# A change to a kernel

A Trainium2 kernel in Tile for eight cores. Each change is traced through the code before it is run; then its result is given, and at the end why.

## The kernel

This version passes the check below. Parts that the changes do not touch are left out, as marked.

~~~python
import numpy as np
from concourse import mybir
from concourse.kernels.custom_comms.operand import DstId, remote_transfer
from concourse.libnrt import PhysicalAddress, get_dma_mask_from_physical, logical_to_physical_core_id
BF = mybir.dt.bfloat16
F32 = mybir.dt.float32
ALU = mybir.AluOpType
ACTF = mybir.ActivationFunctionType
AX = mybir.AxisListType
GROUP = [list(range(8))]
P = 128
NT = 4
D = 256
LK = 77
HEADS = 16
LEVELS = 5
T = 32
EPS = 1e-5
def input_shard_spec():
    b = ("core_a", "core_b")
    return {
        "x": (b, "hbm", None),
        "ctx_768": (b, None, None),
        "L1_ffn_w_gate": ("hbm", None, None),
        "L1_ffn_w_up": ("hbm", None, None),
        "L1_ffn_w_down": ("hbm", None, None),
    }
def _route(arm, rank):
    lg = arm.logical
    src = logical_to_physical_core_id(lg, arm.node_id_4, trn_type="TRN2")
    dst = logical_to_physical_core_id(lg - lg % 8 + rank, arm.node_id_4, trn_type="TRN2")
    pa = PhysicalAddress.from_phys(dst)
    mask = get_dma_mask_from_physical(src, dst)
    return DstId(rid=pa.rid, pnc=pa.pnc), [e for e in range(16) if mask >> e & 1]
def _mask(engines):
    return sum(1 << e for e in engines)
def kernel(tc, ins, outs):
    nc = tc.nc
    V, A, G, PE = nc.vector, nc.scalar, nc.gpsimd, nc.tensor
    def full(k):
        t = ins[k]
        return t[tuple(slice(None) for _ in t.shape)]
# ... lines 43 to 50 left out
    ):
        def psA():
            return pa_pool.tile([P, 2, 512], F32, name="psa")
        def psB(dtype=F32):
            return pb_pool.tile([P, 512 if dtype == F32 else 1024], dtype, name="psb", tag="psb")
        xb = ap.tile([P, NT, D], BF, name="xb")
        nc.sync.dma_start(out=xb[:], in_=full("x").flatten_outer_dims().rearrange("(n p) d -> p n d", p=P))
        ctx = ap.tile([LK, 192], BF, name="ctx")
        A.dma_start(out=ctx[:], in_=full("ctx_768").flatten_outer_dims())
        def load_c(k, n, eng):
            t = wp.tile([P, 2, n], BF, name=k)
            eng.dma_start(out=t[:, 0, :], in_=ins[k][0:128, :])
            eng.dma_start(out=t[:64, 1, :], in_=ins[k][128:192, :])
            return t
        wk0 = load_c("L0_xattn_Wk", 256, A)
        bqk = cp.tile([P, 2, 2], BF, name="bqk")
# ... lines 67 to 69 left out
        wq0T = wp.tile([P, 2, D], BF, name="wq0T")
        nc.sync.dma_start_transpose(out=wq0T[:], in_=full("L0_xattn_Wq"))
        xT = ap.tile([P, 2, 512], BF, name="xT")
        nc.sync.dma_start_transpose(out=xT[:], in_=full("x").flatten_outer_dims())
        wv0 = load_c("L0_xattn_Wv", 256, A)
        bv = cp.tile([1, D], BF, name="bv")
        G.dma_start(out=bv[:], in_=full("L0_xattn_bv").unsqueeze(0))
        gin = cp.tile([P, 4], BF, name="gin")
        G.dma_start(out=gin[:, 0:2], in_=full("g_xattn").partition_broadcast(P))
        G.dma_start(out=gin[:, 2:4], in_=full("g_ffn").partition_broadcast(P))
        gws = cp.tile([8, 2, D], BF, name="gws")
        G.dma_start(out=gws[:, 0, :], in_=full("L0_ffn_gate_w"))
        G.dma_start(out=gws[:, 1, :], in_=full("L1_ffn_gate_w"))
        bo = cp.tile([1, D], BF, name="bo")
        G.dma_start(out=bo[:], in_=full("L1_xattn_bo").unsqueeze(0))
        def wbuf(shape, name):
            return bp.tile(shape, BF, name=name, tag="wbuf")
        w1T, w3T, w2T = [], [], []
        for e in range(8):
            if e % 2 == 0:
                a1 = wbuf([P, 2, 2, 512], f"w1T{e}")
                a3 = wbuf([P, 2, 2, 512], f"w3T{e}")
                a2 = wbuf([P, 2, 4, D], f"w2T{e}")
# ... lines 93 to 95 left out
            nc.sync.dma_start_transpose(out=w1T[e], in_=ins["L0_ffn_w1"][e])
            nc.sync.dma_start_transpose(out=w3T[e], in_=ins["L0_ffn_w3"][e])
            nc.sync.dma_start_transpose(out=w2T[e], in_=ins["L0_ffn_w2"][e])
        wk1 = load_c("L1_xattn_Wk", 1024, nc.sync)
        wv1 = load_c("L1_xattn_Wv", 1024, nc.sync)
        wq1T = wp.tile([P, 8, D], BF, name="wq1T")
        nc.sync.dma_start_transpose(out=wq1T[:], in_=full("L1_xattn_Wq"))
        wo1 = wp.tile([P, 8, D], BF, name="wo1")
        nc.sync.dma_start(out=wo1[:], in_=full("L1_xattn_Wo").rearrange("(t p) d -> p t d", p=P))
        wgT = [wbuf([P, 2, 1024], f"wgT{e}") for e in range(4)]
        wuT = [wbuf([P, 2, 1024], f"wuT{e}") for e in range(4)]
        wdT = [wbuf([P, 8, D], f"wdT{e}") for e in range(4)]
        for e in range(4):
# ... lines 109 to 111 left out
        identf = cp.tile([P, P], F32, name="identf")
        G.memset(identf[:], 0.0)
        G.affine_select(out=identf[:], in_=identf[:], compare_op=ALU.not_equal, fill=1.0,
                        base=0, pattern=[[-1, P]], channel_multiplier=1)
        ident = cp.tile([P, P], BF, name="ident")
        V.tensor_copy(out=ident[:], in_=identf[:])
        ones = cp.tile([P, P], BF, name="ones")
        V.memset(ones[:], 1.0)
        onesm = cp.tile([P, P], F32, name="onesm")
        V.memset(onesm[:], 1.0 / D)
        tri = cp.tile([P, P], BF, name="tri")
        G.affine_select(out=tri[:], in_=ones[:], compare_op=ALU.is_gt, fill=0.0,
                        base=0, pattern=[[1, P]], channel_multiplier=-1)
        iota256 = cp.tile([P, D], F32, name="iota256")
        G.iota(iota256[:], pattern=[[1, D]], base=0, channel_multiplier=0, allow_small_or_imprecise_dtypes=True)
        iob = cp.tile([P, D], BF, name="iob")
        V.tensor_copy(out=iob[:], in_=iota256[:])
        mhalf = cp.tile([P, NT], F32, name="mhalf")
        V.memset(mhalf[:], -0.5)
        tg = cp.tile([P, 4], F32, name="tg")
        A.activation(out=tg[:], in_=gin[:], func=ACTF.Tanh)
        def rstd_of(mv):
            ve = kp.tile([P, NT], F32, name="ve")
            G.tensor_scalar(out=ve[:], in0=mv[:, :, 1], scalar1=EPS, scalar2=None, op0=ALU.add)
            rs = kp.tile([P, NT], F32, name="rstd")
            G.tensor_tensor(out=rs[:], in0=ve[:], in1=mhalf[:], op=ALU.pow)
            return rs
        def stats(src):
            st = kp.tile([P, NT, 6], F32, name="bnst")
            mv = kp.tile([P, NT, 2], F32, name="bnmv")
            for i in range(NT):
                V.bn_stats(out=st[:, i, :], in_=src[:, i, :])
                V.bn_aggr(out=mv[:, i, :], in_=st[:, i, :])
            return mv, rstd_of(mv)
        ctxT = ap.tile([P, 2, LK], BF, name="ctxT")
        pt = psB(BF)
        PE.transpose(out=pt[:, 0:LK], in_=ctx[:, 0:128], identity=ident[:LK, :LK])
        PE.transpose(out=pt[:64, 128:128 + LK], in_=ctx[:, 128:192], identity=ident[:LK, :LK])
        V.tensor_copy(out=ctxT[:, 0, :], in_=pt[:, 0:LK])
        V.tensor_copy(out=ctxT[:64, 1, :], in_=pt[:64, 128:128 + LK])
        CK = ((0, 128), (1, 64))
# ... lines 153 to 157 left out
        kf = ap.tile([P, 2, LK], F32, name="kf")
        khl = ap.tile([P, 2, 2, LK], BF, name="khl")
# ... lines 160 to 162 left out
        V.tensor_copy(out=khl[:, 0], in_=kf[:])
        V.tensor_tensor(out=khl[:, 1], in0=kf[:], in1=khl[:, 0], op=ALU.subtract)
        bqr = ap.tile([P, 2, P], BF, name="bqr")
# ... lines 166 to 173 left out
        bbc = ap.tile([P, LK], F32, name="bbc")
        V.tensor_copy(out=bbc[:], in_=pb[:, 0:LK])
# ... lines 176 to 183 left out
        Af = ap.tile([P, 2, LK], F32, name="Af")
        V.tensor_copy(out=Af[:], in_=pA[:, 0:256].rearrange("p (t k) -> p t k", t=2)[:, :, 0:LK])
# ... lines 186 to 188 left out
        Ac = ap.tile([P, 2, LK], F32, name="Ac")
        V.tensor_tensor(out=Ac[:], in0=Af[:], in1=pm[:, 0:LK].unsqueeze(1).to_broadcast([P, 2, LK]), op=ALU.subtract)
        Ahl = ap.tile([P, 2, 2, LK], BF, name="Ahl")
        V.tensor_copy(out=Ahl[:, 0], in_=Ac[:])
        V.tensor_tensor(out=Ahl[:, 1], in0=Ac[:], in1=Ahl[:, 0], op=ALU.subtract)
# ... lines 194 to 197 left out
        vf = ap.tile([LK, D], F32, name="vf")
        A.copy(out=vf[:], in_=pv[:LK, 0:D])
        _, rstd0 = stats(xb)
        pS = psB()
        for i in range(NT):
            n = 0
# ... lines 204 to 208 left out
        lg = ap.tile([P, NT, LK], F32, name="lg")
# ... lines 210 to 212 left out
        nmx = kp.tile([P, NT], F32, name="nmx")
        V.tensor_reduce(out=nmx[:], in_=lg[:], axis=AX.X, op=ALU.max, negate=True)
        ex = ap.tile([P, NT, LK], F32, name="ex")
        sm = kp.tile([P, NT], F32, name="sm")
        for i in range(NT):
            A.activation(out=ex[:, i, :], in_=lg[:, i, :], func=ACTF.Exp, bias=nmx[:, i:i + 1], accum_out=sm[:, i:i + 1])
        rs = kp.tile([P, NT], F32, name="rs")
        V.reciprocal(out=rs[:], in_=sm[:])
        V.tensor_scalar(out=rs[:], in0=rs[:], scalar1=tg[:, 0:1], scalar2=None, op0=ALU.mult)
        pe_ = psB()
        for i in range(NT):
            PE.transpose(out=pe_[:LK, i * 128:(i + 1) * 128], in_=ex[:, i, :], identity=identf[:])
        eT = ap.tile([LK, 512], F32, name="eT")
        V.tensor_copy(out=eT[:], in_=pe_[:LK, :])
        acc = ap.tile([P, NT, D], F32, name="acc")
        for j in range(2):
            po = psB()
            for i in (2 * j, 2 * j + 1):
                o = po[:, (i % 2) * D:(i % 2 + 1) * D]
                PE.matmul(o, lhsT=eT[:, i * 128:(i + 1) * 128], rhs=vf[:], start=True, stop=True)
                V.scalar_tensor_tensor(out=acc[:, i, :], in0=o, scalar=rs[:, i:i + 1], in1=xb[:, i, :],
                                       op0=ALU.mult, op1=ALU.add)
        gwT = cp.tile([P, 2, 2, 8], F32, name="gwT")
        pt = psB(BF)
        for l in range(2):
            for dt in range(2):
                PE.transpose(out=pt[:, (l * 2 + dt) * 8:(l * 2 + dt + 1) * 8], in_=gws[:, l, dt * 128:(dt + 1) * 128],
                             identity=ident[:8, :8])
        V.tensor_copy(out=gwT[:].rearrange("p l t e -> p (l t e)"), in_=pt[:, 0:32])
        def normalize(mv, rstd, src, dst, dst_b=None):
            for i in range(NT):
                V.tensor_scalar(out=dst[:, i, :], in0=src[:, i, :], scalar1=mv[:, i, 0:1], scalar2=rstd[:, i:i + 1],
                                op0=ALU.subtract, op1=ALU.mult)
                if dst_b is not None:
                    A.copy(out=dst_b[:, i, :], in_=dst[:, i, :])
        def transpose_f32(src, dst_b, dst_f):
            for i in range(NT):
                p = psB()
                for dt in range(2):
                    PE.transpose(out=p[:, dt * 128:(dt + 1) * 128], in_=src[:, i, dt * 128:(dt + 1) * 128],
                                 identity=identf[:])
                pr = p[:, 0:256].rearrange("p (t k) -> p t k", t=2)
                if dst_b is not None:
                    A.copy(out=dst_b[:, :, i * 128:(i + 1) * 128], in_=pr)
                if dst_f is not None:
                    V.tensor_copy(out=dst_f[:, :, i * 128:(i + 1) * 128], in_=pr)
        def gate_logits(xnTf, l):
            p = psB()
            for i in range(NT):
                for dt in range(2):
                    PE.matmul(p[:, i * 8:(i + 1) * 8], lhsT=xnTf[:, dt, i * 128:(i + 1) * 128], rhs=gwT[:, l, dt, :],
                              start=dt == 0, stop=dt == 1)
            return p
        xn = ap.tile([P, NT, D], F32, name="xn", tag="f4", bufs=3)
        xnTf = ap.tile([P, 2, 512], F32, name="xnTf", tag="f4", bufs=3)
        xnT = ap.tile([P, 2, 512], BF, name="xnT")
# ... lines 269 to 272 left out
        gl = ap.tile([P, NT, 8], F32, name="gl")
        V.tensor_copy(out=gl[:].rearrange("p n e -> p (n e)"), in_=pg[:, 0:32])
        m8 = ap.tile([P, NT, 8], F32, name="m8")
        i8 = ap.tile([P, NT, 8], mybir.dt.uint32, name="i8")
# ... lines 277 to 279 left out
        i8f = ap.tile([P, NT, 2], F32, name="i8f")
        V.tensor_copy(out=i8f[:], in_=i8[:, :, 0:2])
        d12 = kp.tile([P, NT], F32, name="d12")
        V.tensor_tensor(out=d12[:], in0=m8[:, :, 1], in1=m8[:, :, 0], op=ALU.subtract)
        e12 = kp.tile([P, NT], F32, name="e12")
        A.activation(out=e12[:], in_=d12[:], func=ACTF.Exp)
        den = kp.tile([P, NT], F32, name="den")
        V.tensor_scalar(out=den[:], in0=e12[:], scalar1=1.0, scalar2=None, op0=ALU.add)
        wt = ap.tile([P, 2, NT], F32, name="wt")
        V.reciprocal(out=wt[:, 0, :], in_=den[:])
        V.tensor_scalar(out=wt[:, 0, :], in0=wt[:, 0, :], scalar1=tg[:, 2:3], scalar2=None, op0=ALU.mult)
        V.tensor_tensor(out=wt[:, 1, :], in0=wt[:, 0, :], in1=e12[:], op=ALU.mult)
        io8 = iota256[:, 0:8].unsqueeze(1).to_broadcast([P, NT, 8])
        wg = ap.tile([P, NT, 8], F32, name="wg")
        oh = [kp.tile([P, NT, 8], F32, name=f"oh{k}") for k in range(2)]
# ... lines 295 to 297 left out
        V.tensor_tensor(out=wg[:], in0=oh[0][:], in1=oh[1][:], op=ALU.add)
        for e in range(8):
            h = kp.tile([P, 4, 512], BF, name="h0", tag="t4", bufs=4)
            for f in range(4):
# ... lines 302 to 308 left out
                s = kp.tile([P, 512], BF, name="s0")
                A.activation(out=s[:], in_=pp[:, 0, :], func=ACTF.Silu)
                V.tensor_tensor(out=h[:, f, :], in0=pp[:, 1, :], in1=s[:], op=ALU.mult)
            for j in range(2):
                po = psB()
                for i in (2 * j, 2 * j + 1):
                    o = po[:, (i % 2) * D:(i % 2 + 1) * D]
                    for f in range(4):
                        PE.matmul(o, lhsT=h[:, f, i * 128:(i + 1) * 128], rhs=w2T[e][:, f, :], start=f == 0, stop=f == 3)
                    V.scalar_tensor_tensor(out=acc[:, i, :], in0=o, scalar=wg[:, i, e:e + 1], in1=acc[:, i, :],
                                           op0=ALU.mult, op1=ALU.add)
        kT1 = ap.tile([P, 8, LK], BF, name="kT1")
        vT1 = ap.tile([P, 8, LK], BF, name="vT1")
        for wsrc, dst in ((wk1, kT1), (wv1, vT1)):
            for q in range(2):
                p = psB()
                for t in range(4):
                    it = q * 4 + t
                    for c, n in CK:
                        PE.matmul(p[:, t * 128:t * 128 + LK], lhsT=wsrc[:n, c, it * 128:(it + 1) * 128], rhs=ctxT[:n, c, :],
                                  start=c == 0, stop=c == 1)
                A.copy(out=dst[:, q * 4:(q + 1) * 4, :], in_=p[:].rearrange("p (t k) -> p t k", t=4)[:, :, 0:LK])
        A1 = ap.tile([P, 2, HEADS, LK], BF, name="A1")
        for dt in range(2):
            for q in range(4):
                for par in range(2):
                    p = psB()
                    for t in range(2):
                        hh = q * 4 + t * 2 + par
                        lo = par * 64
                        PE.matmul(p[:, t * 128:t * 128 + LK], lhsT=wq1T[lo:lo + 64, hh // 2, dt * 128:(dt + 1) * 128],
                                  rhs=kT1[lo:lo + 64, hh // 2, :], start=True, stop=True)
                    A.mul(out=A1[:, dt, :, :].rearrange("p (q t r) k -> p q r t k", q=4, t=2)[:, q, par],
                          in_=p[:, 0:256].rearrange("p (t k) -> p t k", t=2)[:, :, 0:LK], mul=0.125)
        vo_d = nc.dram_tensor("vo_scratch", [HEADS, LK, D], BF)
        vo77 = [wbuf([LK, 8, D], f"vo77{u}") for u in range(2)]
        for q in range(4):
            for par in range(2):
                p = psB()
                for t in range(2):
                    hh = q * 4 + t * 2 + par
                    lo = par * 64
                    PE.matmul(p[:LK, t * D:(t + 1) * D], lhsT=vT1[lo:lo + 64, hh // 2, :], rhs=wo1[lo:lo + 64, hh // 2, :],
                              start=True, stop=True)
                A.copy(out=vo77[q // 2][:].rearrange("k (q t r) d -> k q r t d", q=2, t=2)[:, q % 2, par],
                       in_=p[:LK, :].rearrange("p (t d) -> p t d", t=2))
        for u in range(2):
            A.dma_start(out=vo_d[u * 8:(u + 1) * 8, :, :].rearrange("h k d -> k h d"), in_=vo77[u][:])
        JT = 10
        JL = HEADS * LK - 9 * 128
        vo = ap.tile([P, JT, D], BF, name="vo")
        vflat = vo_d[:, :, :].rearrange("h k d -> (h k) d")
        A.dma_start(out=vo[:, 0:9, :], in_=vflat[0:1152, :].rearrange("(t p) d -> p t d", p=P))
        A.dma_start(out=vo[:JL, 9, :], in_=vflat[1152:1232, :])
        mv, rstd = stats(acc)
        xn2 = ap.tile([P, NT, D], BF, name="xn2")
        normalize(mv, rstd, acc, xn2)
        xn2T = ap.tile([P, 2, 512], BF, name="xn2T")
# ... lines 367 to 372 left out
        for i in range(NT):
            at = kp.tile([P, HEADS, LK], BF, name="at")
            for u in range(2):
# ... lines 376 to 382 left out
                mx = kp.tile([P, 8], F32, name="mx")
                V.tensor_reduce(out=mx[:].rearrange("p (b h) -> p b h", b=2), in_=sv, axis=AX.X, op=ALU.max)
                df = kp.tile([P, 8, LK], F32, name="df")
# ... lines 386 to 388 left out
                ee = kp.tile([P, 8, LK], BF, name="ee")
                A.activation(out=ee[:], in_=df[:], func=ACTF.Exp)
                s1 = kp.tile([P, 8], F32, name="s1")
# ... lines 392 to 396 left out
            aT = kp.tile([P, JT, P], BF, name="aT")
# ... lines 398 to 417 left out
        xn3 = ap.tile([P, NT, D], F32, name="xn3", tag="f4", bufs=3)
        xn3b = ap.tile([P, NT, D], BF, name="xn3b")
        normalize(mv, rstd, acc, xn3, xn3b)
        xn3T = ap.tile([P, 2, 512], F32, name="xn3T", tag="f4", bufs=3)
# ... lines 422 to 424 left out
        mx = kp.tile([P, NT], F32, name="mx1")
        V.tensor_reduce(out=mx[:], in_=pgv, axis=AX.X, op=ALU.max)
        ge = ap.tile([P, NT, 8], F32, name="ge")
        V.tensor_tensor(out=ge[:], in0=pgv, in1=mx[:].unsqueeze(2).to_broadcast([P, NT, 8]), op=ALU.subtract)
        A.activation(out=ge[:], in_=ge[:], func=ACTF.Exp)
        sm = kp.tile([P, NT], F32, name="sm1")
        V.tensor_reduce(out=sm[:], in_=ge[:], axis=AX.X, op=ALU.add)
        V.reciprocal(out=sm[:], in_=sm[:])
        aff = ap.tile([P, 2, NT, 4], F32, name="aff")
        V.tensor_tensor(out=aff[:], in0=ge[:].rearrange("p n (g e) -> p g n e", g=2),
                        in1=sm[:].unsqueeze(1).unsqueeze(3).to_broadcast([P, 2, NT, 4]), op=ALU.mult)
        xg = ap.tile([P, 2, NT, D], BF, name="xg")
        ag = ap.tile([P, 2, NT, 4], F32, name="ag")
        ysum = ap.tile([P, 2, NT, D], BF, name="ysum")
        every = [wbuf([P, 2, NT, D], f"every{k}") for k in range(4)]
        for t in every:
            G.memset(t[:].rearrange("p r n d -> p (r n d)").bitcast(F32), 0.0)
        cc_cm = tc.collective(replica_groups=GROUP, shared_outs=[xg[:], ag[:], ysum[:]] + [t[:] for t in every], sems=4)
        cc = cc_cm.__enter__()
        for arm in tc.SwitchCoreId([mybir.EngineType.Pool], n=512):
            r = arm.logical % 8
            tr = []
            for q in (0, 1):
                dst, en = _route(arm, (r & 6) | q)
                mine = en[q * 8:q * 8 + 8]
                tr.append(remote_transfer(dst_ids=[dst], dma_engine_mask=_mask(mine), remote_sem=cc.sems[0].sem,
                                          src=aff[:, q], dst=ag[:, r & 1]))
            cc.remote_dma_fused(tr)
            tr = []
            for q in (0, 1):
                dst, en = _route(arm, (r & 6) | q)
                mine = en[q * 8:q * 8 + 8]
                tr.append(remote_transfer(dst_ids=[dst], dma_engine_mask=_mask(mine), remote_sem=cc.sems[1].sem,
                                          src=xn3b[:], dst=xg[:, r & 1]))
            cc.remote_dma_fused(tr)
        cc.wait_inc(cc.sems[0], 16, acquire=[ag[:]])
        cc.wait_inc(cc.sems[1], 16, acquire=[xg[:]])
        a = ag[:].rearrange("p g n e -> p (g n) e")
        step = 1.0 / T
        thr = ap.tile([P, 4, T], F32, name="thr")
        iot = iota256[:, 0:T].unsqueeze(1).to_broadcast([P, 4, T])
        V.tensor_scalar(out=thr[:], in0=iot, scalar1=step, scalar2=None, op0=ALU.mult)
        lo = ap.tile([P, 4], F32, name="lo")
        V.memset(lo[:], 0.0)
        for lv in range(LEVELS):
            mk = kp.tile([P, 8, 4, T], BF, name="mk")
            for t in range(8):
                V.tensor_tensor(out=mk[:, t], in0=a[:, t, :].unsqueeze(2).to_broadcast([P, 4, T]), in1=thr[:], op=ALU.is_ge)
            pc = psB()
            for t in range(8):
                PE.matmul(pc[:, 0:4 * T], lhsT=ones[:], rhs=mk[:, t].rearrange("p e t -> p (e t)"), start=t == 0, stop=t == 7)
            gk = kp.tile([P, 4, T], F32, name="gk")
            V.tensor_scalar(out=gk[:].rearrange("p e t -> p (e t)"), in0=pc[:, 0:4 * T], scalar1=255.5, scalar2=step,
                            op0=ALU.is_ge, op1=ALU.mult)
            nn = kp.tile([P, 4], F32, name="nn")
            V.tensor_reduce(out=nn[:], in_=gk[:], axis=AX.X, op=ALU.add)
            V.scalar_tensor_tensor(out=lo[:], in0=nn[:], scalar=-step, in1=lo[:], op0=ALU.add, op1=ALU.add)
            if lv < LEVELS - 1:
                step = step / T
                V.scalar_tensor_tensor(out=thr[:], in0=iot, scalar=step, in1=lo[:].unsqueeze(2).to_broadcast([P, 4, T]),
                                       op0=ALU.mult, op1=ALU.add)
        hi = kp.tile([P, 4], F32, name="hi")
        V.tensor_scalar(out=hi[:], in0=lo[:], scalar1=step, scalar2=None, op0=ALU.add)
        m2 = ap.tile([P, 8, 2, 4], BF, name="m2")
        V.tensor_tensor(out=m2[:, :, 0, :], in0=a, in1=hi[:].unsqueeze(1).to_broadcast([P, 8, 4]), op=ALU.is_ge)
        ge_lo = kp.tile([P, 8, 4], BF, name="ge_lo")
        V.tensor_tensor(out=ge_lo[:], in0=a, in1=lo[:].unsqueeze(1).to_broadcast([P, 8, 4]), op=ALU.is_ge)
        V.tensor_tensor(out=m2[:, :, 1, :], in0=ge_lo[:], in1=m2[:, :, 0, :], op=ALU.subtract)
        m2f = m2[:].rearrange("p t k e -> p (t k e)")
        pp_ = psB()
        PE.matmul(pp_[:, 0:64], lhsT=tri[:], rhs=m2f, start=True, stop=False)
        for s in range(1, 8):
            PE.matmul(pp_[:, s * 8:64], lhsT=ones[:], rhs=m2f[:, 0:64 - s * 8], start=False, stop=s == 7)
        pn = psB()
        for t in range(8):
            PE.matmul(pn[:, 0:8], lhsT=ones[:], rhs=m2f[:, t * 8:(t + 1) * 8], start=t == 0, stop=t == 7)
        cgt = kp.tile([P, 4], F32, name="cgt")
        V.tensor_copy(out=cgt[:], in_=pn[:, 0:4])
        ppv = pp_[:, 0:64].rearrange("p (t k e) -> p t k e", t=8, k=2)
        pe1 = kp.tile([P, 8, 4], F32, name="pe1")
        V.tensor_tensor(out=pe1[:], in0=ppv[:, :, 1, :], in1=cgt[:].unsqueeze(1).to_broadcast([P, 8, 4]), op=ALU.add)
        V.tensor_tensor(out=pe1[:], in0=pe1[:], in1=m2[:, :, 1, :], op=ALU.mult)
        pg1 = kp.tile([P, 8, 4], F32, name="pg1")
        V.tensor_tensor(out=pg1[:], in0=ppv[:, :, 0, :], in1=m2[:, :, 0, :], op=ALU.mult)
        V.tensor_tensor(out=pe1[:], in0=pe1[:], in1=pg1[:], op=ALU.add)
        un = kp.tile([P, 8, 4], F32, name="un")
        V.tensor_scalar(out=un[:], in0=ge_lo[:], scalar1=-4096.0, scalar2=4096.0, op0=ALU.mult, op1=ALU.add)
        pos = ap.tile([P, 8, 4], F32, name="pos")
        V.tensor_tensor(out=pos[:], in0=pe1[:], in1=un[:], op=ALU.add)
        ab = ap.tile([P, 8, 4], BF, name="ab")
        V.tensor_copy(out=ab[:], in_=a)
        xgt = xg[:].rearrange("p g n d -> p (g n) d")
        PT = [wbuf([P, 2, 8, P], f"PT{e}") for e in range(4)]
        xe = ap.tile([P, 4, 2, D], BF, name="xe")
        for e in range(4):
            Pm = kp.tile([P, 8, D], BF, name="Pm", tag="t4", bufs=4)
# ... lines 521 to 523 left out
            for dt in range(2):
                for t in range(8):
                    PE.matmul(px[:, dt * D:(dt + 1) * D], lhsT=xgt[:, t, dt * 128:(dt + 1) * 128], rhs=Pm[:, t, :],
                              start=t == 0, stop=t == 7)
            xi = kp.tile([P, 2, D], BF, name="xi")
# ... lines 529 to 534 left out
            gsl = kp.tile([P, 2], F32, name="gsl")
# ... lines 536 to 542 left out
            h = kp.tile([P, 8, D], BF, name="h1", tag="t4", bufs=4)
            for ip in range(4):
# ... lines 545 to 551 left out
                s_ = kp.tile([P, 512], BF, name="s1t")
# ... lines 553 to 556 left out
            for rh in range(2):
                for i in range(8):
                    PE.matmul(pd[:, rh * D:(rh + 1) * D], lhsT=h[:, i, rh * 128:(rh + 1) * 128], rhs=wdT[e][:, i, :],
                              start=i == 0, stop=i == 7)
                V.tensor_scalar(out=xe[:, e, rh, :], in0=pd[:, rh * D:(rh + 1) * D], scalar1=gsl[:, rh:rh + 1], scalar2=None,
                                op0=ALU.mult)
        yt = ap.tile([P, 8, D], BF, name="yt", tag="f4", bufs=3)
        for t in range(8):
            py = psB()
            n = 0
            for e in range(4):
                for rh in range(2):
                    PE.matmul(py[:, 0:D], lhsT=PT[e][:, rh, t, :], rhs=xe[:, e, rh, :], start=n == 0, stop=n == 7)
                    n += 1
            A.copy(out=yt[:, t, :], in_=py[:, 0:D])
        for arm in tc.SwitchCoreId([mybir.EngineType.Pool], n=512):
            r = arm.logical % 8
            tr = []
            for q in (0, 1):
                dst, en = _route(arm, (r & 6) | q)
                mine = en[q * 8:q * 8 + 8]
                tr.append(remote_transfer(dst_ids=[dst], dma_engine_mask=_mask(mine), remote_sem=cc.sems[2].sem,
                                          src=yt[:, q * 4:(q + 1) * 4, :], dst=ysum[:, r & 1]))
            cc.remote_dma_fused(tr)
        cc.wait_inc(cc.sems[2], 16, acquire=[ysum[:]])
        fin = ap.tile([P, NT, D], BF, name="fin")
        for i in range(NT):
            yy = kp.tile([P, D], BF, name="yy")
            V.tensor_tensor(out=yy[:], in0=ysum[:, 0, i, :], in1=ysum[:, 1, i, :], op=ALU.add)
            V.scalar_tensor_tensor(out=fin[:, i, :], in0=yy[:], scalar=tg[:, 3:4], in1=acc[:, i, :], op0=ALU.mult, op1=ALU.add)
        for arm in tc.SwitchCoreId([mybir.EngineType.Pool], n=512):
            r = arm.logical % 8
            dst, en = _route(arm, 0)
            cc.remote_dma_fused([remote_transfer(dst_ids=[dst], dma_engine_mask=_mask(en[:8]), remote_sem=cc.sems[3].sem,
                                                 src=fin[:], dst=every[r // 2][:, r % 2])])
            if r == 0:
                cc.wait_inc(cc.sems[3], 64, acquire=[t[:] for t in every])
        cc_cm.__exit__(None, None, None)
        of = outs[0][:, :, :].flatten_outer_dims().rearrange("(r n p) d -> p r n d", p=P, n=NT)
        for r in range(8):
            nc.sync.dma_start(out=of[:, r], in_=every[r // 2][:, r % 2])
~~~

## The check

Each version is built for the chip and then run in the instruction-level simulator with its race detector on. The run must end, and the outputs must be finite and agree with the reference within bounds. A version can fail by a data race, a semaphore race, a deadlock, NaN or inf, wrong values, a read of memory that it has not written, or a refusal by the build. The simulator fills memory that was never written with NaN and refuses most reads of bytes that still belong to an earlier tile. Tile gives a tile its slot at its first write; tiles of one tag take their slots in the order in which the code first writes them, while other ready work may be reordered; a deadlock over slots is found when the kernel is built.

## Change 1, to the kernel above

~~~diff
--- before.py
+++ after.py
@@ -84,6 +84,12 @@
         G.dma_start(out=bo[:], in_=full("L1_xattn_bo").unsqueeze(0))
         def wbuf(shape, name):
             return bp.tile(shape, BF, name=name, tag="wbuf")
+        wk1 = load_c("L1_xattn_Wk", 1024, nc.sync)
+        wv1 = load_c("L1_xattn_Wv", 1024, nc.sync)
+        wq1T = wp.tile([P, 8, D], BF, name="wq1T")
+        nc.sync.dma_start_transpose(out=wq1T[:], in_=full("L1_xattn_Wq"))
+        wo1 = wp.tile([P, 8, D], BF, name="wo1")
+        nc.sync.dma_start(out=wo1[:], in_=full("L1_xattn_Wo").rearrange("(t p) d -> p t d", p=P))
         w1T, w3T, w2T = [], [], []
         for e in range(8):
             if e % 2 == 0:
@@ -96,12 +102,6 @@
             nc.sync.dma_start_transpose(out=w1T[e], in_=ins["L0_ffn_w1"][e])
             nc.sync.dma_start_transpose(out=w3T[e], in_=ins["L0_ffn_w3"][e])
             nc.sync.dma_start_transpose(out=w2T[e], in_=ins["L0_ffn_w2"][e])
-        wk1 = load_c("L1_xattn_Wk", 1024, nc.sync)
-        wv1 = load_c("L1_xattn_Wv", 1024, nc.sync)
-        wq1T = wp.tile([P, 8, D], BF, name="wq1T")
-        nc.sync.dma_start_transpose(out=wq1T[:], in_=full("L1_xattn_Wq"))
-        wo1 = wp.tile([P, 8, D], BF, name="wo1")
-        nc.sync.dma_start(out=wo1[:], in_=full("L1_xattn_Wo").rearrange("(t p) d -> p t d", p=P))
         wgT = [wbuf([P, 2, 1024], f"wgT{e}") for e in range(4)]
         wuT = [wbuf([P, 2, 1024], f"wuT{e}") for e in range(4)]
         wdT = [wbuf([P, 8, D], f"wdT{e}") for e in range(4)]
@@ -126,6 +126,23 @@
         G.iota(iota256[:], pattern=[[1, D]], base=0, channel_multiplier=0, allow_small_or_imprecise_dtypes=True)
         iob = cp.tile([P, D], BF, name="iob")
         V.tensor_copy(out=iob[:], in_=iota256[:])
+        jcol = cp.tile([P, 1], F32, name="jcol")
+        pcol = cp.tile([P, 1], F32, name="pcol")
+        G.iota(pcol[:], pattern=[[0, 1]], base=0, channel_multiplier=1, allow_small_or_imprecise_dtypes=True)
+        sel4 = cp.tile([P, 4], F32, name="sel4")
+        G.memset(sel4[:], 0.0)
+        G.affine_select(out=sel4[:], in_=sel4[:], compare_op=ALU.not_equal, fill=1.0,
+                        base=0, pattern=[[-T, 4]], channel_multiplier=1)
+        blk = cp.tile([P, P], BF, name="blk")
+        G.memset(blk[:], 0.0)
+        jg = cp.tile([P, 1], F32, name="jg")
+        V.memset(jg[:], 0.0)
+        for g in range(4):
+            V.memset(blk[g * T:(g + 1) * T, g * T:(g + 1) * T], 1.0)
+            V.memset(jg[g * T:(g + 1) * T, :], float(g * T))
+        V.tensor_tensor(out=jcol[:], in0=pcol[:], in1=jg[:], op=ALU.subtract)
+        onef = cp.tile([P, P], F32, name="onef")
+        V.memset(onef[:], 1.0)
         mhalf = cp.tile([P, NT], F32, name="mhalf")
         V.memset(mhalf[:], -0.5)
         tg = cp.tile([P, 4], F32, name="tg")
@@ -197,6 +214,13 @@
         PE.matmul(pv[:LK, 0:D], lhsT=ones[0:1, 0:LK], rhs=bv[0:1, :], start=False, stop=True)
         vf = ap.tile([LK, D], F32, name="vf")
         A.copy(out=vf[:], in_=pv[:LK, 0:D])
+        gwT = cp.tile([P, 2, 2, 8], F32, name="gwT")
+        pt = psB(BF)
+        for l in range(2):
+            for dt in range(2):
+                PE.transpose(out=pt[:, (l * 2 + dt) * 8:(l * 2 + dt + 1) * 8], in_=gws[:, l, dt * 128:(dt + 1) * 128],
+                             identity=ident[:8, :8])
+        V.tensor_copy(out=gwT[:].rearrange("p l t e -> p (l t e)"), in_=pt[:, 0:32])
         _, rstd0 = stats(xb)
         pS = psB()
         for i in range(NT):
@@ -216,6 +240,17 @@
         sm = kp.tile([P, NT], F32, name="sm")
         for i in range(NT):
             A.activation(out=ex[:, i, :], in_=lg[:, i, :], func=ACTF.Exp, bias=nmx[:, i:i + 1], accum_out=sm[:, i:i + 1])
+        kT1 = ap.tile([P, 8, LK], BF, name="kT1")
+        vT1 = ap.tile([P, 8, LK], BF, name="vT1")
+        for wsrc, dst in ((wk1, kT1), (wv1, vT1)):
+            for q in range(2):
+                p = psB()
+                for t in range(4):
+                    it = q * 4 + t
+                    for c, n in CK:
+                        PE.matmul(p[:, t * 128:t * 128 + LK], lhsT=wsrc[:n, c, it * 128:(it + 1) * 128], rhs=ctxT[:n, c, :],
+                                  start=c == 0, stop=c == 1)
+                A.copy(out=dst[:, q * 4:(q + 1) * 4, :], in_=p[:].rearrange("p (t k) -> p t k", t=4)[:, :, 0:LK])
         rs = kp.tile([P, NT], F32, name="rs")
         V.reciprocal(out=rs[:], in_=sm[:])
         V.tensor_scalar(out=rs[:], in0=rs[:], scalar1=tg[:, 0:1], scalar2=None, op0=ALU.mult)
@@ -232,13 +267,6 @@
                 PE.matmul(o, lhsT=eT[:, i * 128:(i + 1) * 128], rhs=vf[:], start=True, stop=True)
                 V.scalar_tensor_tensor(out=acc[:, i, :], in0=o, scalar=rs[:, i:i + 1], in1=xb[:, i, :],
                                        op0=ALU.mult, op1=ALU.add)
-        gwT = cp.tile([P, 2, 2, 8], F32, name="gwT")
-        pt = psB(BF)
-        for l in range(2):
-            for dt in range(2):
-                PE.transpose(out=pt[:, (l * 2 + dt) * 8:(l * 2 + dt + 1) * 8], in_=gws[:, l, dt * 128:(dt + 1) * 128],
-                             identity=ident[:8, :8])
-        V.tensor_copy(out=gwT[:].rearrange("p l t e -> p (l t e)"), in_=pt[:, 0:32])
         def normalize(mv, rstd, src, dst, dst_b=None):
             for i in range(NT):
                 V.tensor_scalar(out=dst[:, i, :], in0=src[:, i, :], scalar1=mv[:, i, 0:1], scalar2=rstd[:, i:i + 1],
@@ -263,6 +291,38 @@
                     PE.matmul(p[:, i * 8:(i + 1) * 8], lhsT=xnTf[:, dt, i * 128:(i + 1) * 128], rhs=gwT[:, l, dt, :],
                               start=dt == 0, stop=dt == 1)
             return p
+        A1 = ap.tile([P, 2, HEADS, LK], BF, name="A1")
+        for dt in range(2):
+            for q in range(4):
+                for par in range(2):
+                    p = psB()
+                    for t in range(2):
+                        hh = q * 4 + t * 2 + par
+                        lo = par * 64
+                        PE.matmul(p[:, t * 128:t * 128 + LK], lhsT=wq1T[lo:lo + 64, hh // 2, dt * 128:(dt + 1) * 128],
+                                  rhs=kT1[lo:lo + 64, hh // 2, :], start=True, stop=True)
+                    A.mul(out=A1[:, dt, :, :].rearrange("p (q t r) k -> p q r t k", q=4, t=2)[:, q, par],
+                          in_=p[:, 0:256].rearrange("p (t k) -> p t k", t=2)[:, :, 0:LK], mul=0.125)
+        vo_d = nc.dram_tensor("vo_scratch", [HEADS, LK, D], BF)
+        vo77 = [wbuf([LK, 8, D], f"vo77{u}") for u in range(2)]
+        for q in range(4):
+            for par in range(2):
+                p = psB()
+                for t in range(2):
+                    hh = q * 4 + t * 2 + par
+                    lo = par * 64
+                    PE.matmul(p[:LK, t * D:(t + 1) * D], lhsT=vT1[lo:lo + 64, hh // 2, :], rhs=wo1[lo:lo + 64, hh // 2, :],
+                              start=True, stop=True)
+                A.copy(out=vo77[q // 2][:].rearrange("k (q t r) d -> k q r t d", q=2, t=2)[:, q % 2, par],
+                       in_=p[:LK, :].rearrange("p (t d) -> p t d", t=2))
+        for u in range(2):
+            A.dma_start(out=vo_d[u * 8:(u + 1) * 8, :, :].rearrange("h k d -> k h d"), in_=vo77[u][:])
+        JT = 10
+        JL = HEADS * LK - 9 * 128
+        vo = ap.tile([P, JT, D], BF, name="vo")
+        vflat = vo_d[:, :, :].rearrange("h k d -> (h k) d")
+        A.dma_start(out=vo[:, 0:9, :], in_=vflat[0:1152, :].rearrange("(t p) d -> p t d", p=P))
+        A.dma_start(out=vo[:JL, 9, :], in_=vflat[1152:1232, :])
         xn = ap.tile([P, NT, D], F32, name="xn", tag="f4", bufs=3)
         xnTf = ap.tile([P, 2, 512], F32, name="xnTf", tag="f4", bufs=3)
         xnT = ap.tile([P, 2, 512], BF, name="xnT")
@@ -317,49 +377,6 @@
                         PE.matmul(o, lhsT=h[:, f, i * 128:(i + 1) * 128], rhs=w2T[e][:, f, :], start=f == 0, stop=f == 3)
                     V.scalar_tensor_tensor(out=acc[:, i, :], in0=o, scalar=wg[:, i, e:e + 1], in1=acc[:, i, :],
                                            op0=ALU.mult, op1=ALU.add)
-        kT1 = ap.tile([P, 8, LK], BF, name="kT1")
-        vT1 = ap.tile([P, 8, LK], BF, name="vT1")
-        for wsrc, dst in ((wk1, kT1), (wv1, vT1)):
-            for q in range(2):
-                p = psB()
-                for t in range(4):
-                    it = q * 4 + t
-                    for c, n in CK:
-                        PE.matmul(p[:, t * 128:t * 128 + LK], lhsT=wsrc[:n, c, it * 128:(it + 1) * 128], rhs=ctxT[:n, c, :],
-                                  start=c == 0, stop=c == 1)
-                A.copy(out=dst[:, q * 4:(q + 1) * 4, :], in_=p[:].rearrange("p (t k) -> p t k", t=4)[:, :, 0:LK])
-        A1 = ap.tile([P, 2, HEADS, LK], BF, name="A1")
-        for dt in range(2):
-            for q in range(4):
-                for par in range(2):
-                    p = psB()
-                    for t in range(2):
-                        hh = q * 4 + t * 2 + par
-                        lo = par * 64
-                        PE.matmul(p[:, t * 128:t * 128 + LK], lhsT=wq1T[lo:lo + 64, hh // 2, dt * 128:(dt + 1) * 128],
-                                  rhs=kT1[lo:lo + 64, hh // 2, :], start=True, stop=True)
-                    A.mul(out=A1[:, dt, :, :].rearrange("p (q t r) k -> p q r t k", q=4, t=2)[:, q, par],
-                          in_=p[:, 0:256].rearrange("p (t k) -> p t k", t=2)[:, :, 0:LK], mul=0.125)
-        vo_d = nc.dram_tensor("vo_scratch", [HEADS, LK, D], BF)
-        vo77 = [wbuf([LK, 8, D], f"vo77{u}") for u in range(2)]
-        for q in range(4):
-            for par in range(2):
-                p = psB()
-                for t in range(2):
-                    hh = q * 4 + t * 2 + par
-                    lo = par * 64
-                    PE.matmul(p[:LK, t * D:(t + 1) * D], lhsT=vT1[lo:lo + 64, hh // 2, :], rhs=wo1[lo:lo + 64, hh // 2, :],
-                              start=True, stop=True)
-                A.copy(out=vo77[q // 2][:].rearrange("k (q t r) d -> k q r t d", q=2, t=2)[:, q % 2, par],
-                       in_=p[:LK, :].rearrange("p (t d) -> p t d", t=2))
-        for u in range(2):
-            A.dma_start(out=vo_d[u * 8:(u + 1) * 8, :, :].rearrange("h k d -> k h d"), in_=vo77[u][:])
-        JT = 10
-        JL = HEADS * LK - 9 * 128
-        vo = ap.tile([P, JT, D], BF, name="vo")
-        vflat = vo_d[:, :, :].rearrange("h k d -> (h k) d")
-        A.dma_start(out=vo[:, 0:9, :], in_=vflat[0:1152, :].rearrange("(t p) d -> p t d", p=P))
-        A.dma_start(out=vo[:JL, 9, :], in_=vflat[1152:1232, :])
         mv, rstd = stats(acc)
         xn2 = ap.tile([P, NT, D], BF, name="xn2")
         normalize(mv, rstd, acc, xn2)
@@ -433,68 +450,94 @@
         aff = ap.tile([P, 2, NT, 4], F32, name="aff")
         V.tensor_tensor(out=aff[:], in0=ge[:].rearrange("p n (g e) -> p g n e", g=2),
                         in1=sm[:].unsqueeze(1).unsqueeze(3).to_broadcast([P, 2, NT, 4]), op=ALU.mult)
-        xg = ap.tile([P, 2, NT, D], BF, name="xg")
-        ag = ap.tile([P, 2, NT, 4], F32, name="ag")
-        ysum = ap.tile([P, 2, NT, D], BF, name="ysum")
         every = [wbuf([P, 2, NT, D], f"every{k}") for k in range(4)]
         for t in every:
             G.memset(t[:].rearrange("p r n d -> p (r n d)").bitcast(F32), 0.0)
-        cc_cm = tc.collective(replica_groups=GROUP, shared_outs=[xg[:], ag[:], ysum[:]] + [t[:] for t in every], sems=4)
+        xgp = ap.tile([P, NT, D], BF, name="xgp")
+        agp = ap.tile([P, NT, 4], F32, name="agp")
+        ysum = ap.tile([P, NT, D], BF, name="ysum")
+        par = cp.tile([P, 2], F32, name="par")
+        cc_cm = tc.collective(replica_groups=GROUP, shared_outs=[xgp[:], agp[:], ysum[:]] + [t[:] for t in every], sems=6)
         cc = cc_cm.__enter__()
         for arm in tc.SwitchCoreId([mybir.EngineType.Pool], n=512):
             r = arm.logical % 8
-            tr = []
-            for q in (0, 1):
-                dst, en = _route(arm, (r & 6) | q)
-                mine = en[q * 8:q * 8 + 8]
-                tr.append(remote_transfer(dst_ids=[dst], dma_engine_mask=_mask(mine), remote_sem=cc.sems[0].sem,
-                                          src=aff[:, q], dst=ag[:, r & 1]))
-            cc.remote_dma_fused(tr)
-            tr = []
-            for q in (0, 1):
-                dst, en = _route(arm, (r & 6) | q)
-                mine = en[q * 8:q * 8 + 8]
-                tr.append(remote_transfer(dst_ids=[dst], dma_engine_mask=_mask(mine), remote_sem=cc.sems[1].sem,
-                                          src=xn3b[:], dst=xg[:, r & 1]))
-            cc.remote_dma_fused(tr)
-        cc.wait_inc(cc.sems[0], 16, acquire=[ag[:]])
-        cc.wait_inc(cc.sems[1], 16, acquire=[xg[:]])
-        a = ag[:].rearrange("p g n e -> p (g n) e")
+            dst, en = _route(arm, r ^ 1)
+            cc.remote_dma_fused([remote_transfer(dst_ids=[dst], dma_engine_mask=_mask(en), remote_sem=cc.sems[0].sem,
+                                                 src=aff[:, 1 - (r & 1)], dst=agp[:])])
+            cc.remote_dma_fused([remote_transfer(dst_ids=[dst], dma_engine_mask=_mask(en), remote_sem=cc.sems[1].sem,
+                                                 src=xn3b[:], dst=xgp[:])])
+            G.memset(par[:, 0:1], float(r & 1))
+            G.memset(par[:, 1:2], float(1 - (r & 1)))
+        a = ap.tile([P, 8, 4], F32, name="a")
+        own = kp.tile([P, NT, 4], F32, name="own")
+        V.tensor_scalar(out=own[:], in0=aff[:, 0], scalar1=par[:, 1:2], scalar2=None, op0=ALU.mult)
+        V.scalar_tensor_tensor(out=a[:, 0:4, :], in0=aff[:, 1], scalar=par[:, 0:1], in1=own[:], op0=ALU.mult, op1=ALU.add)
+        qm = ap.tile([P, 2, P], BF, name="qm")
+        for k in range(2):
+            V.tensor_scalar(out=qm[:, k, :], in0=ones[:], scalar1=par[:, k:k + 1], scalar2=None, op0=ALU.mult)
+        cc.wait_inc(cc.sems[0], 16, acquire=[agp[:]])
+        V.tensor_copy(out=a[:, 4:8, :], in_=agp[:])
+        ar = ap.tile([P, 8, P], F32, name="ar", tag="f4", bufs=3)
+        prow = psA()
+        arep = ap.tile([P, 8, 4, T], F32, name="arep", tag="f4", bufs=3)
+        for g, eng in ((0, A.copy), (1, V.tensor_copy)):
+            eng(out=arep[:, 4 * g:4 * g + 4], in_=a[:, 4 * g:4 * g + 4, :].unsqueeze(3).to_broadcast([P, 4, 4, T]))
+        for t in range(8):
+            PE.matmul(prow[:, t // 4, (t % 4) * 128:(t % 4 + 1) * 128],
+                      lhsT=arep[:, t].rearrange("p e j -> p (e j)"), rhs=identf[:], start=True, stop=True)
+            if t % 4 == 3:
+                eng = A.copy if t == 3 else V.tensor_copy
+                eng(out=ar[:, t - 3:t + 1, :].rearrange("p t k -> p (t k)"), in_=prow[:, t // 4, :])
+        arf = ar[:].rearrange("p t k -> p (t k)")
         step = 1.0 / T
-        thr = ap.tile([P, 4, T], F32, name="thr")
-        iot = iota256[:, 0:T].unsqueeze(1).to_broadcast([P, 4, T])
-        V.tensor_scalar(out=thr[:], in0=iot, scalar1=step, scalar2=None, op0=ALU.mult)
-        lo = ap.tile([P, 4], F32, name="lo")
-        V.memset(lo[:], 0.0)
+        thr = kp.tile([P, 1], F32, name="thr")
+        V.tensor_scalar(out=thr[:], in0=jcol[:], scalar1=step, scalar2=None, op0=ALU.mult)
+        lo1 = kp.tile([P, 1], F32, name="lo1")
+        V.memset(lo1[:], 0.0)
+        junk = kp.tile([P, 1024], BF, name="junk", tag="t4", bufs=4)
         for lv in range(LEVELS):
-            mk = kp.tile([P, 8, 4, T], BF, name="mk")
-            for t in range(8):
-                V.tensor_tensor(out=mk[:, t], in0=a[:, t, :].unsqueeze(2).to_broadcast([P, 4, T]), in1=thr[:], op=ALU.is_ge)
+            cnt = kp.tile([P, 1], F32, name="cnt")
+            V.tensor_scalar(out=junk[:], in0=arf, scalar1=thr[:], scalar2=None, op0=ALU.is_ge, op1=ALU.add, accum_out=cnt[:])
+            gk = kp.tile([P, 1], BF, name="gk")
+            V.tensor_scalar(out=gk[:], in0=cnt[:], scalar1=255.5, scalar2=step, op0=ALU.is_ge, op1=ALU.mult)
             pc = psB()
-            for t in range(8):
-                PE.matmul(pc[:, 0:4 * T], lhsT=ones[:], rhs=mk[:, t].rearrange("p e t -> p (e t)"), start=t == 0, stop=t == 7)
-            gk = kp.tile([P, 4, T], F32, name="gk")
-            V.tensor_scalar(out=gk[:].rearrange("p e t -> p (e t)"), in0=pc[:, 0:4 * T], scalar1=255.5, scalar2=step,
-                            op0=ALU.is_ge, op1=ALU.mult)
-            nn = kp.tile([P, 4], F32, name="nn")
-            V.tensor_reduce(out=nn[:], in_=gk[:], axis=AX.X, op=ALU.add)
-            V.scalar_tensor_tensor(out=lo[:], in0=nn[:], scalar=-step, in1=lo[:], op0=ALU.add, op1=ALU.add)
+            PE.matmul(pc[:, 0:1], lhsT=blk[:], rhs=gk[:], start=True, stop=True)
+            base = kp.tile([P, 1], F32, name="base")
+            V.tensor_scalar(out=base[:], in0=lo1[:], scalar1=-step, scalar2=None, op0=ALU.add)
+            lo2 = kp.tile([P, 1], F32, name="lo2")
+            if lv < LEVELS - 1:
+                nb = kp.tile([P, 1], F32, name="nb")
+                V.scalar_tensor_tensor(out=nb[:], in0=jcol[:], scalar=step / T, in1=base[:], op0=ALU.mult, op1=ALU.add)
+                thr = kp.tile([P, 1], F32, name="thr")
+                V.tensor_tensor(out=thr[:], in0=pc[:, 0:1], in1=nb[:], op=ALU.add)
+            V.tensor_tensor(out=lo2[:], in0=pc[:, 0:1], in1=base[:], op=ALU.add)
+            lo1 = lo2
             if lv < LEVELS - 1:
                 step = step / T
-                V.scalar_tensor_tensor(out=thr[:], in0=iot, scalar=step, in1=lo[:].unsqueeze(2).to_broadcast([P, 4, T]),
-                                       op0=ALU.mult, op1=ALU.add)
-        hi = kp.tile([P, 4], F32, name="hi")
-        V.tensor_scalar(out=hi[:], in0=lo[:], scalar1=step, scalar2=None, op0=ALU.add)
+        lsel = kp.tile([P, 2, 4], F32, name="lsel")
+        V.tensor_scalar(out=lsel[:, 0, :], in0=sel4[:], scalar1=lo1[:], scalar2=None, op0=ALU.mult)
+        V.scalar_tensor_tensor(out=lsel[:, 1, :], in0=sel4[:], scalar=step, in1=lsel[:, 0, :], op0=ALU.mult, op1=ALU.add)
+        plo = psB()
+        PE.matmul(plo[:, 0:8], lhsT=onef[:], rhs=lsel[:].rearrange("p k e -> p (k e)"), start=True, stop=True)
+        lohi = kp.tile([P, 2, 4], F32, name="lohi")
+        V.tensor_copy(out=lohi[:].rearrange("p k e -> p (k e)"), in_=plo[:, 0:8])
+        lo, hi = lohi[:, 0, :], lohi[:, 1, :]
         m2 = ap.tile([P, 8, 2, 4], BF, name="m2")
-        V.tensor_tensor(out=m2[:, :, 0, :], in0=a, in1=hi[:].unsqueeze(1).to_broadcast([P, 8, 4]), op=ALU.is_ge)
+        V.tensor_tensor(out=m2[:, :, 0, :], in0=a[:], in1=hi.unsqueeze(1).to_broadcast([P, 8, 4]), op=ALU.is_ge)
         ge_lo = kp.tile([P, 8, 4], BF, name="ge_lo")
-        V.tensor_tensor(out=ge_lo[:], in0=a, in1=lo[:].unsqueeze(1).to_broadcast([P, 8, 4]), op=ALU.is_ge)
+        V.tensor_tensor(out=ge_lo[:], in0=a[:], in1=lo.unsqueeze(1).to_broadcast([P, 8, 4]), op=ALU.is_ge)
         V.tensor_tensor(out=m2[:, :, 1, :], in0=ge_lo[:], in1=m2[:, :, 0, :], op=ALU.subtract)
         m2f = m2[:].rearrange("p t k e -> p (t k e)")
         pp_ = psB()
         PE.matmul(pp_[:, 0:64], lhsT=tri[:], rhs=m2f, start=True, stop=False)
-        for s in range(1, 8):
-            PE.matmul(pp_[:, s * 8:64], lhsT=ones[:], rhs=m2f[:, 0:64 - s * 8], start=False, stop=s == 7)
+        for s in range(1, 4):
+            for g in (0, 32):
+                PE.matmul(pp_[:, g + s * 8:g + 32], lhsT=ones[:], rhs=m2f[:, g:g + 32 - s * 8], start=False, stop=False)
+        for s in range(4):
+            for k, g in enumerate((0, 32)):
+                PE.matmul(pp_[:, g:g + 32].rearrange("p (t c) -> p t c", t=4), lhsT=qm[:, k, :],
+                          rhs=m2[:, 4 - 4 * k + s].rearrange("p k e -> p (k e)").unsqueeze(1).to_broadcast([P, 4, 8]),
+                          start=False, stop=s == 3 and k == 1)
         pn = psB()
         for t in range(8):
             PE.matmul(pn[:, 0:8], lhsT=ones[:], rhs=m2f[:, t * 8:(t + 1) * 8], start=t == 0, stop=t == 7)
@@ -512,8 +555,8 @@
         pos = ap.tile([P, 8, 4], F32, name="pos")
         V.tensor_tensor(out=pos[:], in0=pe1[:], in1=un[:], op=ALU.add)
         ab = ap.tile([P, 8, 4], BF, name="ab")
-        V.tensor_copy(out=ab[:], in_=a)
-        xgt = xg[:].rearrange("p g n d -> p (g n) d")
+        V.tensor_copy(out=ab[:], in_=a[:])
+        cc.wait_inc(cc.sems[1], 16, acquire=[xgp[:]])
         PT = [wbuf([P, 2, 8, P], f"PT{e}") for e in range(4)]
         xe = ap.tile([P, 4, 2, D], BF, name="xe")
         for e in range(4):
@@ -523,7 +566,7 @@
             px = psB()
             for dt in range(2):
                 for t in range(8):
-                    PE.matmul(px[:, dt * D:(dt + 1) * D], lhsT=xgt[:, t, dt * 128:(dt + 1) * 128], rhs=Pm[:, t, :],
+                    PE.matmul(px[:, dt * D:(dt + 1) * D], lhsT=(xn3b if t < 4 else xgp)[:, t % 4, dt * 128:(dt + 1) * 128], rhs=Pm[:, t, :],
                               start=t == 0, stop=t == 7)
             xi = kp.tile([P, 2, D], BF, name="xi")
             V.tensor_copy(out=xi[:].rearrange("p t r -> p (t r)"), in_=px[:])
@@ -560,38 +603,45 @@
                               start=i == 0, stop=i == 7)
                 V.tensor_scalar(out=xe[:, e, rh, :], in0=pd[:, rh * D:(rh + 1) * D], scalar1=gsl[:, rh:rh + 1], scalar2=None,
                                 op0=ALU.mult)
-        yt = ap.tile([P, 8, D], BF, name="yt", tag="f4", bufs=3)
-        for t in range(8):
+        def scatter(t):
             py = psB()
             n = 0
             for e in range(4):
                 for rh in range(2):
                     PE.matmul(py[:, 0:D], lhsT=PT[e][:, rh, t, :], rhs=xe[:, e, rh, :], start=n == 0, stop=n == 7)
                     n += 1
-            A.copy(out=yt[:, t, :], in_=py[:, 0:D])
-        for arm in tc.SwitchCoreId([mybir.EngineType.Pool], n=512):
-            r = arm.logical % 8
-            tr = []
-            for q in (0, 1):
-                dst, en = _route(arm, (r & 6) | q)
-                mine = en[q * 8:q * 8 + 8]
-                tr.append(remote_transfer(dst_ids=[dst], dma_engine_mask=_mask(mine), remote_sem=cc.sems[2].sem,
-                                          src=yt[:, q * 4:(q + 1) * 4, :], dst=ysum[:, r & 1]))
-            cc.remote_dma_fused(tr)
-        cc.wait_inc(cc.sems[2], 16, acquire=[ysum[:]])
+            return py
+        yt = ap.tile([P, NT, D], BF, name="yt")
         fin = ap.tile([P, NT, D], BF, name="fin")
-        for i in range(NT):
-            yy = kp.tile([P, D], BF, name="yy")
-            V.tensor_tensor(out=yy[:], in0=ysum[:, 0, i, :], in1=ysum[:, 1, i, :], op=ALU.add)
-            V.scalar_tensor_tensor(out=fin[:, i, :], in0=yy[:], scalar=tg[:, 3:4], in1=acc[:, i, :], op0=ALU.mult, op1=ALU.add)
-        for arm in tc.SwitchCoreId([mybir.EngineType.Pool], n=512):
-            r = arm.logical % 8
-            dst, en = _route(arm, 0)
-            cc.remote_dma_fused([remote_transfer(dst_ids=[dst], dma_engine_mask=_mask(en[:8]), remote_sem=cc.sems[3].sem,
-                                                 src=fin[:], dst=every[r // 2][:, r % 2])])
-            if r == 0:
-                cc.wait_inc(cc.sems[3], 64, acquire=[t[:] for t in every])
+        for n in range(NT):
+            py = scatter(4 + n)
+            A.copy(out=yt[:, n, :], in_=py[:, 0:D])
+            if n % 2 == 1:
+                for arm in tc.SwitchCoreId([mybir.EngineType.Pool], n=512):
+                    r = arm.logical % 8
+                    dst, en = _route(arm, r ^ 1)
+                    cc.remote_dma_fused([remote_transfer(dst_ids=[dst], dma_engine_mask=_mask(en),
+                                                         remote_sem=cc.sems[2 + n // 2].sem,
+                                                         src=yt[:, n - 1:n + 1, :], dst=ysum[:, n - 1:n + 1, :])])
+        for n in range(NT):
+            py = scatter(n)
+            V.scalar_tensor_tensor(out=acc[:, n, :], in0=py[:, 0:D], scalar=tg[:, 3:4], in1=acc[:, n, :],
+                                   op0=ALU.mult, op1=ALU.add)
+            if n % 2 == 1:
+                hs = slice(n - 1, n + 1)
+                cc.wait_inc(cc.sems[2 + n // 2], 16, acquire=[ysum[:, hs, :]])
+                V.scalar_tensor_tensor(out=fin[:, hs, :], in0=ysum[:, hs, :], scalar=tg[:, 3:4], in1=acc[:, hs, :],
+                                       op0=ALU.mult, op1=ALU.add)
+                for arm in tc.SwitchCoreId([mybir.EngineType.Pool], n=512):
+                    r = arm.logical % 8
+                    dst, en = _route(arm, 0)
+                    cc.remote_dma_fused([remote_transfer(dst_ids=[dst], dma_engine_mask=_mask(en[:8]),
+                                                         remote_sem=cc.sems[4 + n // 2].sem,
+                                                         src=fin[:, hs, :], dst=every[r // 2][:, r % 2, hs, :])])
+                    if r == 0:
+                        cc.wait_inc(cc.sems[4 + n // 2], 64, acquire=[t[:, :, hs, :] for t in every])
         cc_cm.__exit__(None, None, None)
         of = outs[0][:, :, :].flatten_outer_dims().rearrange("(r n p) d -> p r n d", p=P, n=NT)
-        for r in range(8):
-            nc.sync.dma_start(out=of[:, r], in_=every[r // 2][:, r % 2])
+        for h in range(2):
+            for r in range(8):
+                (nc.sync if r % 2 else A).dma_start(out=of[:, r, 2 * h:2 * h + 2], in_=every[r // 2][:, r % 2, 2 * h:2 * h + 2])
~~~

### Trace

1. Hunks in order.
 - The loads of `wk1`, `wv1`, `wq1T`, `wo1` move ahead of the `w1T/w3T/w2T` transposes on the sync queue.
 - New constants: `jcol`, `pcol`, `sel4`, `blk`, `jg`, `onef`.
 - `gwT` moves earlier, with its `psb` tile. `kT1`/`vT1` move between the Exp and `rs` (4 `psb` tiles).
 - `A1` (16 `psb` tiles), `vo77` (2 `wbuf` tiles, 8 `psb` tiles) and `vo` move ahead of `xn` and the L0 expert loop.
 - `xg/ag/ysum` become `xgp/agp/ysum` halves; the collective has 6 semaphores and new `par`, `a`, `qm`.
 - The threshold search is rewritten through `arep`, `prow`, `ar` (tag `f4`), `junk` (tag `t4`), `cnt`, `blk`.
 - The prefix sums are split by group with `qm`. The gather reads `xn3b` or `xgp`.
 - The combine, the exchange and the output go by halves.

2. Sync queue loads. `wk1` and the other three are in `wp`, each with its own name, so no slot is shared. Their readers `kT1`, `A1` and `vo77` come after them in both positions. The moved names are defined before use: `ctxT` and `CK` precede the new `kT1` place, and `wo1` and `wq1T` are written by the moved loads. This closes at once.

3. `gwT` reads `gws` and `ident`, both written earlier, and its `psb` tile is emptied by `V.tensor_copy(out=gwT...`. The four `kT1`/`vT1` tiles need only `wk1`, `wv1`, `ctxT`, and `A.copy` empties each into `ap` tiles. None waits for later work. The same holds for the 16 `A1` tiles, emptied by `A.mul` into `A1`.

4. `vo77` is different: its destination is `wbuf([LK, 8, D], ...)`, tag `wbuf`. Question: does its first write need a slot that only later work frees? The tiles before it in first-write order are `w1T`, `w3T`, `w2T` for e = 0, 2, 4, 6, which is 12 tiles, and `wgT`, `wuT`, `wdT`, four each, another 12. The load lines of the latter (109 to 111) are left out, but they sit in the loop directly after the allocations and ahead of the new `vo77` place. So `vo77[0]` is tile 25 and `vo77[1]` is tile 26. Every tile of the tag is 4096 bytes per partition, for instance 2·2·512·2.

5. The `bufs` of the `wbuf` pool is in the left-out lines 43 to 50. A bound follows from the version that passes, since the diff does not touch it. Printed tiles of that version, one buffer each unless stated, bytes per partition:
 - `wp`: 3·1024 + 4·4096 would give 19456 (`wk0`, `wv0`, `wq0T`, then `wk1`, `wv1`, `wq1T`, `wo1`).
 - `ap`: `f4` 12288, `vo` 5120, `A1` 4928, `acc`, `xg`, `ysum`, `xe` 4096 each, eight of 2048 (`xb`, `xT`, `eT`, `xnT`, `xn2`, `xn2T`, `xn3b`, `fin`), `lg`, `ex`, `kT1`, `vT1` 1232 each, and the small ones about 7.1 KB. Total about 67200.
 - `kp`: `t4` 16384, `at`, `df` 2464 each, `aT` 2560, `mk` 2048, `ee` 1232, `s0`, `xi`, `s1t` 1024 each, others about 2.1 KB. Total about 32400.
 - `cp`: about 5500.
 The sum is about 124550. The Trainium skill's SBUF page gives 224 KiB active and about 208 KiB usable. About 212,800 − 124550 leaves about 88,250, so at most 21 slots. Even with all 224 KiB (229376) there would be 25. More buffers in `kp` only lower this. So `vo77[1]`, and in the usable space `vo77[0]` too, must take a slot that an earlier tile gave back.

6. Who gives one back? The first 24 tiles are read by the L0 expert loop (`rhs=w2T[e][:, f, :]`, and the left-out gate and up products) and by the L1 expert loop (`rhs=wdT[e]`). In the new order both stand after `vo77` in the code. Nothing before `vo77` reads any `wbuf` tile. With 21 slots, tile 22 already needs a release, which is harmless for a sync DMA that merely waits; tile 25 needs four releases.

7. Question: can the L0 expert loop run ahead while the `vo77` copies wait? The text lets other ready work be reordered, but tiles of one tag are first written in code order. The `vo77` loop makes eight `psb` tiles, `p = psB()` for q = 0..3 and par = 0, 1. Trip (0,0): the two matmuls into `p` are ready once `vT1` and `wo1` are there, so `p` takes a `psb` slot. Its only reader is `A.copy(out=vo77[q // 2]...`, which waits for a `wbuf` slot, so `p` is held. Trips (0,1), (1,0), (1,1) likewise for `vo77[0]`, and (2,0) to (3,1) for `vo77[1]`.

8. PSUM count. A bank is 2 KiB and there are 8. `psA` tiles are `[P, 2, 512]` F32, two banks each, with at least one buffer, so `psb` has at most 6 slots. Eight held tiles exceed 6: by the seventh trip at the latest the tag is full of tiles awaiting `vo77`.

9. Does the L0 expert loop need `psb`? Its input `xnT` is made from `xn` in the left-out lines 269 to 272; the printed `transpose_f32` takes `p = psB()`, and `gate_logits` takes another, giving the `pg` that `gl` copies. Even apart from that, `po = psB()` is printed inside the loop, and the matmul reading `w2T[e]` writes it. All of these are written after the eight `vo77` tiles in tag order, so none can get a slot. `w2T` of pair 0 is never released by that route, and `w1T` and `w3T` wait for `xnT`.

10. The cycle: `vo77` copy → `wbuf` slot → L0 experts' reads → `psb` slot → `vo77` copy. In the version before the change the `vo77` loop followed the expert loop, whose `psb` tiles came first in tag order, so the twelve L0 slots were freed independently. Here nothing outside the cycle can break it, and a slot deadlock is found at build time.

11. One correction to step 5's reach: with 25 slots `vo77[0]` would get one and only four `psb` tiles would be held at `vo77[1]`, so six slots might let `psb` work stay. That case needs the descriptor scratch area as well as single buffers everywhere; with 208 KiB both tiles wait and all eight are held.

12. Remaining places, briefly. `arep` is 8·4·32·4 = 4096 bytes and `ar` 8·128·4 = 4096, equal to the `f4` slot. `junk` is 2048 in `t4`. `gk` in BF holds 0 or 2^-5, 2^-10, ..., exact. `blk` sums each 32-partition group, so `pc` gives the count times step. `sel4` marks partition 32e in column e, so `onef` spreads `lo1` of group e exactly once. `par[:, 1:2]` is 1 on even ranks, choosing `aff[:, 0]` as own, and `aff[:, 1 - (r & 1)]` goes to the partner.

13. The prefix split: even ranks order own first, and `qm` column 1 (ones on even) adds `m2[:, 0..3]` to columns 32 to 63. `k = 1` gives index 4 − 4 + s = s and g = 32, as it should. Semaphores: indices 2, 3 for `ysum` halves and 4, 5 for `every`, each with one wait; 8 senders × 8 engines fit the wait of 64 as the old one did. `blk` memsets start at partitions 0, 32, 64, 96. No earlier failure appears.

14. Weighing: the slot cycle of steps 4 to 10 is met while the kernel is built, on every schedule that keeps tag order, and before any simulation. The one unseen quantity, `bufs`, is bounded by space. The forecast is a deadlock over slots between `wbuf` and `psb`.

Verdict before the run: it deadlocks (chance of passing: 10 in 100).

### Result

The version deadlocked.

~~~text
concourse.bass_interp.DeadlockException: Deadlock detected!
Tile psb_505 (needed by I-506, InstMatmult from kernel.py::314) is waiting for a slot of tag 'psb' (without tag= or offset=, a tile's tag is its name) of pool 'psB' (bufs=4); all of that tag's slots are held by psb_489, psb_493, psb_497, psb_501.
Tile wdT1_197 (needed by I-205, InstDmaTransposeAnt from kernel.py::111) is waiting for a slot of tag 'wbuf' of pool 'big' (bufs=17); all of that tag's slots are held by w1T0_152, w1T2_161, w1T4_170, w1T6_179, w2T0_154, w2T2_163, w2T4_172, w2T6_181, w3T0_153, w3T2_162, w3T4_171, w3T6_180, wdT0_196, wgT0_188, wgT1_189, wuT0_192, wuT1_193.
If the tiles on a line above must be live at the same time, raise bufs= for their tag or give some of them another tag.
Core 0, ins I-206, InstDmaTransposeAnt from kernel.py::109 deadlocked waiting for instruction I-205, InstDmaTransposeAnt from kernel.py::111 to start in instruction I-206
Core 0, ins I-207, InstDmaTransposeAnt from kernel.py::110 deadlocked waiting for instruction I-206, InstDmaTransposeAnt from kernel.py::109 to start in instruction I-207
Core 0, ins I-208, InstDmaTransposeAnt from kernel.py::111 deadlocked waiting for instruction I-207, InstDmaTransposeAnt from kernel.py::110 to start in instruction I-208
Core 0, ins I-209, InstDmaTransposeAnt from kernel.py::109 deadlocked waiting for instruction I-208, InstDmaTransposeAnt from kernel.py::111 to start in instruction I-209
Core 0, ins I-210, InstDmaTransposeAnt from kernel.py::110 deadlocked waiting for instruction I-209, InstDmaTransposeAnt from kernel.py::109 to start in instruction I-210
Core 0, ins I-211, InstDmaTransposeAnt from kernel.py::111 deadlocked waiting for instruction I-210, InstDmaTransposeAnt from kernel.py::110 to start in instruction I-211
Core 0, ins I-492, InstTensorCopy from kernel.py::316 deadlocked waiting for instruction I-211, InstDmaTransposeAnt from kernel.py::111 to start in instruction I-492
[cut]
~~~

## Trying a fix

Step 10 names this cycle. In the message, which is cut, four `psb` slots are held while `psb_505` waits, and `wdT1_197`, tile 18 of `wbuf`, finds all 17 slots held. A repair must give `vo77` slots that need no L0 expert read; `f4` has three of 4096 bytes.

~~~diff
--- before.py
+++ after.py
@@ -305,5 +305,5 @@
                           in_=p[:, 0:256].rearrange("p (t k) -> p t k", t=2)[:, :, 0:LK], mul=0.125)
         vo_d = nc.dram_tensor("vo_scratch", [HEADS, LK, D], BF)
-        vo77 = [wbuf([LK, 8, D], f"vo77{u}") for u in range(2)]
+        vo77 = [ap.tile([LK, 8, D], BF, name=f"vo77{u}", tag="f4", bufs=3) for u in range(2)]
         for q in range(4):
             for par in range(2):
~~~

Both `vo77` tiles precede `xn` in tag `f4`, need only `vT1` and `wo1`, and are freed by their stores, so `psb` drains. `xnTf` merely waits for the first store. No bytes are added. In `wbuf`, 12 weights, 4 `every` tiles and `PT0` make exactly 17, and `PT1` follows expert 0's reads. The unrun search, halves and six semaphores may still hide a fault. Chance of passing: 77 in 100.

The patched version passed the check.

The run confirms that the build orders every instruction and that the simulated values hold; the patched version was not run on a chip. It cures the fault and keeps the early `vo77` loop, giving up the freedom of `xnTf`, now fourth in `f4`, from the first `vo_d` store. The try's "must give `vo77` slots" is too strong: moving the `vo77` loop back behind the L0 expert loop would also break the cycle.

## Why change 1 failed

The deciding rule, that tiles of one tag get their slots in the order in which the code first writes them, comes from the statement of the check. Before the change it protected the same lines: the L0 expert loop's `psb` tiles came ahead of those of `vo77`, so the loop could run and free its twelve `wbuf` slots while the `vo77` copies waited.

On a chip. The build stops while the instructions are being ordered, so no program exists and nothing reaches a chip.

The trace in hindsight. The forecast of a deadlock was right. Steps 4 to 10 decided it: 24 `wbuf` tiles precede `vo77`, its `psb` tiles fill the tag and stay held behind its copies, and the expert loop cannot pass them.

Recounted, step 11's "all eight are held" is false. Step 8 caps `psb` at six slots, and the message shows four tiles held with the fifth waiting. The bounds of 21 `wbuf` and 6 `psb` slots hold; the true numbers are 17 and 4, so the jam comes at the fifth `psb` tile, within step 8's "by the seventh trip at the latest". The result settles step 11's 25-slot doubt.

Step 4 rested on left-out transpose lines, which the message bears out; step 9 rested partly on the left-out making of `xnT`. Step 6's waiting transpose, harmless alone, is the `wdT1` link that the message names.

To carry over. When a block moves ahead of the loop that frees a shared tag, count that tag's earlier tiles against its slots, then count the PSUM tiles the waiting copies hold and ask whether the freeing loop must take the same PSUM tag later.
